# Attention scores by per-head differences accumulated in PSUM: key stacks, row maxima, score tiles, the last-keys operand and their constants

A Trainium2 kernel in raw Bass, reviewed for correctness before it was run.

## The reference

~~~python
import numpy as np
import jax
import jax.numpy as jnp
def _softmax(x, axis=-1):
    return jax.nn.softmax(x, axis=axis)
def _gelu(x):
    return jax.nn.gelu(x, approximate=True)
def _silu(x):
    return jax.nn.silu(x)
def _sigmoid(x):
    return jax.nn.sigmoid(x)
def _layernorm(x, axis=-1, eps=1e-05):
    m = jnp.mean(x, axis=axis, keepdims=True)
    v = jnp.var(x, axis=axis, keepdims=True)
    return (x - m) / jnp.sqrt(v + eps)
def _scatter_add(tgt, idx, src, axis=0):
    return tgt.at[idx].add(src)
def _segment_sum(src, seg, n):
    return jax.ops.segment_sum(src, seg, n)
kernel_name = 'mk_xattn_ffn_d1_seqx_r8_d8a6bd'
def setup_inputs(seed: int=0):
    np.random.seed(seed)
    _w = jnp.asarray
    def _rec_inputs():
        import jax
        import jax.numpy as jnp
        _rk = jax.random.key(seed)
        x = 7.22e-05 + 1 * jax.random.normal(jax.random.fold_in(_rk, 1), (4, 512, 128), jnp.float32)
        _lenS = 512 - jax.random.randint(jax.random.fold_in(_rk, 7), (4,), 0, max(1, 512 // 4) + 1, jnp.int32)
        _lenS2 = 154 - jax.random.randint(jax.random.fold_in(_rk, 8), (4,), 0, max(1, 154 // 4) + 1, jnp.int32)
        _ctx_1024P = jax.random.normal(jax.random.fold_in(_rk, 11), (4, 16, 128), jnp.float32)
        _ctx_1024c = jax.random.dirichlet(jax.random.fold_in(_rk, 511), 0.3 * jnp.ones((16,), jnp.float32), (4, 154))
        _ctx_1024t = jnp.einsum('bsk,bkd->bsd', _ctx_1024c, _ctx_1024P)
        _ctx_1024t = _ctx_1024t * jax.lax.rsqrt(jnp.mean(jnp.square(_ctx_1024t)) + 1e-12) * 0.953939
        ctx_1024 = 4.13588e-05 + 0.999923 * (_ctx_1024t + 0.3 * jax.random.normal(jax.random.fold_in(_rk, 611), (4, 154, 128), jnp.float32))
        _validS = jnp.arange(512)[None, :] < _lenS[:, None]
        _validS2 = jnp.arange(154)[None, :] < _lenS2[:, None]
        _causal = jnp.tril(jnp.ones((512, 512), dtype=bool))
        mask_SxS2_ik0 = jnp.where(jnp.broadcast_to(_validS2[0:1, :], (512, 154)), 0, 1).astype(jnp.int32)
        return (x, ctx_1024, mask_SxS2_ik0)
    x, ctx_1024, mask_SxS2_ik0 = _rec_inputs()
    def _L0_xattn_setup():
        import jax, jax.numpy as jnp
        import numpy as np
        D_MODEL = 128
        N_HEADS = 16
        D_K = D_MODEL // N_HEADS
        B, L = (4, 256)
        key = jax.random.key(seed)
        ks = jax.random.split(key, 12)
        s_in = 1.0 / np.sqrt(D_MODEL)
        inp = {'Q': jax.random.normal(ks[0], (B, L, D_MODEL), jnp.float32), 'K': jax.random.normal(ks[1], (B, L, D_MODEL), jnp.float32), 'V': jax.random.normal(ks[2], (B, L, D_MODEL), jnp.float32), 'attn_mask': jnp.tril(jnp.ones((L, L), jnp.int32)), 'Wq': jax.random.normal(ks[3], (D_MODEL, D_MODEL), jnp.float32) * s_in, 'bq': jnp.zeros((D_MODEL,), jnp.float32), 'Wk': jax.random.normal(ks[4], (D_MODEL, D_MODEL), jnp.float32) * s_in, 'bk': jnp.zeros((D_MODEL,), jnp.float32), 'Wv': jax.random.normal(ks[5], (D_MODEL, D_MODEL), jnp.float32) * s_in, 'bv': jnp.zeros((D_MODEL,), jnp.float32), 'Wo': jax.random.normal(ks[6], (D_MODEL, D_MODEL), jnp.float32) * s_in, 'bo': jnp.zeros((D_MODEL,), jnp.float32)}
        return inp
    _L0_xattn_all = _L0_xattn_setup()
    _L0_xattn_in = {k: v for k, v in _L0_xattn_all.items() if k in ('Wq', 'bq', 'Wk', 'bk', 'Wv', 'bv', 'Wo', 'bo')}
    del _L0_xattn_all
    def _L0_ffn_setup():
        import jax, jax.numpy as jnp
        import numpy as np
        B, T, D = (2, 128, 128)
        E = 16
        H = 256
        K = 2
        HS = H * 2
        key = jax.random.key(seed)
        ks = jax.random.split(key, 16)
        s = 0.02
        f32 = jnp.float32
        return {'x': jax.random.normal(ks[0], (B, T, D), f32), 'Wg': jax.random.normal(ks[1], (D, E), f32) * s, 'W1': jax.random.normal(ks[2], (E, D, H), f32) * s, 'b1': jax.random.normal(ks[3], (E, H), f32) * s, 'W11': jax.random.normal(ks[4], (E, D, H), f32) * s, 'b11': jax.random.normal(ks[5], (E, H), f32) * s, 'W2': jax.random.normal(ks[6], (E, H, D), f32) * s, 'b2': jax.random.normal(ks[7], (E, D), f32) * s, 'Ws1': jax.random.normal(ks[8], (D, HS), f32) * s, 'bs1': jax.random.normal(ks[9], (HS,), f32) * s, 'Ws11': jax.random.normal(ks[10], (D, HS), f32) * s, 'bs11': jax.random.normal(ks[11], (HS,), f32) * s, 'Ws2': jax.random.normal(ks[12], (HS, D), f32) * s, 'bs2': jax.random.normal(ks[13], (D,), f32) * s}
    _L0_ffn_all = _L0_ffn_setup()
    _L0_ffn_in = {k: v for k, v in _L0_ffn_all.items() if k in ('Wg', 'W1', 'b1', 'W11', 'b11', 'W2', 'b2', 'Ws1', 'bs1', 'Ws11', 'bs11', 'Ws2', 'bs2')}
    del _L0_ffn_all
    return {'x': x, 'ctx_1024': ctx_1024, 'mask_SxS2_ik0': mask_SxS2_ik0, 'L0_xattn_Wq': _L0_xattn_in['Wq'], 'L0_xattn_bq': _L0_xattn_in['bq'], 'L0_xattn_Wk': _L0_xattn_in['Wk'], 'L0_xattn_bk': _L0_xattn_in['bk'], 'L0_xattn_Wv': _L0_xattn_in['Wv'], 'L0_xattn_bv': _L0_xattn_in['bv'], 'L0_xattn_Wo': _L0_xattn_in['Wo'], 'L0_xattn_bo': _L0_xattn_in['bo'], 'L0_ffn_Wg': _L0_ffn_in['Wg'], 'L0_ffn_W1': _L0_ffn_in['W1'], 'L0_ffn_b1': _L0_ffn_in['b1'], 'L0_ffn_W11': _L0_ffn_in['W11'], 'L0_ffn_b11': _L0_ffn_in['b11'], 'L0_ffn_W2': _L0_ffn_in['W2'], 'L0_ffn_b2': _L0_ffn_in['b2'], 'L0_ffn_Ws1': _L0_ffn_in['Ws1'], 'L0_ffn_bs1': _L0_ffn_in['bs1'], 'L0_ffn_Ws11': _L0_ffn_in['Ws11'], 'L0_ffn_bs11': _L0_ffn_in['bs11'], 'L0_ffn_Ws2': _L0_ffn_in['Ws2'], 'L0_ffn_bs2': _L0_ffn_in['bs2']}
def reference(x, ctx_1024, mask_SxS2_ik0, L0_xattn_Wq, L0_xattn_bq, L0_xattn_Wk, L0_xattn_bk, L0_xattn_Wv, L0_xattn_bv, L0_xattn_Wo, L0_xattn_bo, L0_ffn_Wg, L0_ffn_W1, L0_ffn_b1, L0_ffn_W11, L0_ffn_b11, L0_ffn_W2, L0_ffn_b2, L0_ffn_Ws1, L0_ffn_bs1, L0_ffn_Ws11, L0_ffn_bs11, L0_ffn_Ws2, L0_ffn_bs2):
    import jax
    import jax.numpy as jnp
    def _L0_xattn_ref(Q, K, V, Wq, bq, Wk, bk, Wv, bv, Wo, bo, attn_mask):
        import jax, jax.numpy as jnp
        import numpy as np
        D_MODEL = 128
        N_HEADS = 16
        D_K = D_MODEL // N_HEADS
        B, L = (4, 256)
        Bq, Lq, D = Q.shape
        Lk = K.shape[1]
        q = (Q @ Wq.T + bq).reshape(Bq, Lq, N_HEADS, D_K).transpose(0, 2, 1, 3)
        k = (K @ Wk.T + bk).reshape(Bq, Lk, N_HEADS, D_K).transpose(0, 2, 1, 3)
        v = (V @ Wv.T + bv).reshape(Bq, Lk, N_HEADS, D_K).transpose(0, 2, 1, 3)
        scores = jnp.einsum('bhqd,bhkd->bhqk', q, k) / jnp.sqrt(jnp.float32(D_K))
        mask = attn_mask[None, None, :, :]
        scores = jnp.where(mask == 0, jnp.float32(-jnp.inf), scores)
        attn = jax.nn.softmax(scores, axis=-1)
        out = jnp.einsum('bhqk,bhkd->bhqd', attn, v)
        out = out.transpose(0, 2, 1, 3).reshape(Bq, Lq, D)
        return out @ Wo.T + bo
    def _L0_ffn_ref(x, Wg, W1, b1, W11, b11, W2, b2, Ws1, bs1, Ws11, bs11, Ws2, bs2):
        import jax, jax.numpy as jnp
        import numpy as np
        B, T, D = (2, 128, 128)
        E = 16
        H = 256
        K = 2
        HS = H * 2
        b, t, d = x.shape
        xf = x.reshape(b * t, d)
        n = xf.shape[0]
        logits = xf @ Wg
        _, topi = jax.lax.top_k(logits, K)
        mask = jnp.zeros((n, E), bool).at[jnp.arange(n)[:, None], topi].set(True)
        gates = jax.nn.softmax(jnp.where(mask, logits, -jnp.inf), axis=-1)
        y = jnp.zeros_like(xf)
        for e in range(E):
            h = jax.nn.silu(xf @ W1[e] + b1[e]) * (xf @ W11[e] + b11[e])
            y = y + (h @ W2[e] + b2[e]) * gates[:, e, None]
        z = jax.nn.silu(xf @ Ws1 + bs1) * (xf @ Ws11 + bs11) @ Ws2 + bs2
        return (y + z).reshape(b, t, d)
    x = x + _L0_xattn_ref(_layernorm(x, axis=-1), ctx_1024, ctx_1024, L0_xattn_Wq, L0_xattn_bq, L0_xattn_Wk, L0_xattn_bk, L0_xattn_Wv, L0_xattn_bv, L0_xattn_Wo, L0_xattn_bo, mask_SxS2_ik0)
    x = x + _L0_ffn_ref(_layernorm(x, axis=-1), L0_ffn_Wg, L0_ffn_W1, L0_ffn_b1, L0_ffn_W11, L0_ffn_b11, L0_ffn_W2, L0_ffn_b2, L0_ffn_Ws1, L0_ffn_bs1, L0_ffn_Ws11, L0_ffn_bs11, L0_ffn_Ws2, L0_ffn_bs2)
    return x
_drawn_inputs = setup_inputs
def setup_inputs(seed=0):
    import zlib
    import numpy as np
    out = dict(_drawn_inputs(seed))
    spreads = {'L0_xattn_bq': (0.0, 0.301),
     'L0_xattn_bk': (0.0, 2.0),
     'L0_xattn_bv': (0.0, 0.1),
     'L0_xattn_bo': (0.0, 0.1)}
    factors = {'L0_ffn_Wg': 4.531,
     'L0_ffn_W1': 8.0,
     'L0_ffn_b1': 8.0,
     'L0_ffn_W11': 8.0,
     'L0_ffn_b11': 8.0,
     'L0_ffn_W2': 8.0,
     'L0_ffn_b2': 18.719,
     'L0_ffn_Ws1': 5.557,
     'L0_ffn_bs1': 8.0,
     'L0_ffn_Ws11': 5.548,
     'L0_ffn_bs11': 8.0,
     'L0_ffn_Ws2': 5.498,
     'L0_ffn_bs2': 13.423}
    for name, (base, spread) in spreads.items():
        noise = np.random.default_rng([zlib.crc32(name.encode()), seed]).standard_normal(out[name].shape)
        drawn = base * np.exp(spread * noise) if base else spread * noise
        out[name] = jnp.asarray(drawn.astype(out[name].dtype))
    for name, factor in factors.items():
        out[name] = (out[name] * factor).astype(out[name].dtype)
    return out
~~~

## The kernel before

This version passed the check below.

Parts that the change does not touch are left out, as marked.

~~~python
from contextlib import ExitStack
import concourse.bass as bass
from concourse import mybir
ALU = mybir.AluOpType
ACT = mybir.ActivationFunctionType
AX = mybir.AxisListType
F32 = mybir.dt.float32
F32R = mybir.dt.float32r
BF16 = mybir.dt.bfloat16
I32 = mybir.dt.int32
U32 = mybir.dt.uint32
P = 128
B, S, D = 4, 512, 128
NH, DK = 16, 8
SK = 154
SKP = 160
SKM = SK + 2
NG, HG = 4, 4
NE, H = 16, 256
NX = 18
NT = B * S // P
QT = S // P
TOK = B * S
EPS = 1e-5
MASKED = -float(2 ** 100)
BIG = 1e30
TILES = 2 * TOK // P + NE
SLOTS = TILES * P
RUN = TILES - 1
SETTLED = NE + 2 * (TOK - S) // P
PIECES = tuple((QT * c, QT) for c in range(B - 1)) + ((NT - QT, QT // 2), (NT - QT // 2, QT // 2))
GROUPS = (0, 4, 5, 1, 6, 7, 2, 8, 9, 3, 10, 11)
FILL = 8
XW = D + 2
C_ID = 0
C_MQ = 128
C_MK = 129
C_SELM = 130
C_SELO = 134
C_EPS = 138
C_DESC = 139
C_UP = 155
C_T128 = 283
C_TILE = C_T128 + NE
C_SPARE = C_TILE + TILES
C_DEST = C_SPARE + TILES
C_QUAD = C_DEST + 2 * NT
C_ROW = C_QUAD + HG
C_FIRST = C_ROW + 1
C_LAST = C_FIRST + 1
C_END = C_LAST + 32
V_BQ, V_BK, V_B1, V_B11 = 0, 4, 8, 12
V_END = 16
CW = SKP + P
WE = 2 * H + 2 * D
WB = 2 * H + 4
WU = WB + D
RP = 5
RW = 8
RH = 3
RF = 8
class Chain:
    def __init__(self, eng, sem):
        self.eng, self.sem, self.base, self.i, self.per, self.k = eng, sem, 0, 0, 0, 0
    def then(self, ins):
        self.k += 1
        ins.then_inc(self.sem, 1)
        self.eng.wait_ge(self.sem, self.i * self.per + (self.base + self.k))
    def enter(self, i, per, first):
        self.base, self.i, self.per, self.k = self.base + self.k - first * per, i, per, 0
    def leave(self, end):
        assert self.k == self.per, (self.k, self.per)
        self.base, self.i, self.per, self.k = self.base + end * self.per, 0, 0, 0
def reach(eng, sem, i, per, k):
    if isinstance(i, int) and i * per + k <= 0:
        return
    eng.wait_ge(sem, i * per + k)
def first_of(i):
    return isinstance(i, int) and i == 0
# ... lines 80 to 83 left out
def build(nc, x, ctx_t, wq, wk, wv, wo, mask_q, mask_k, bias_cols, bv_rows, bo_rows, bs_rows, wg,
          w_shared, w_up, w_down, consts, out):
    stack = ExitStack()
    with stack:
        def sb(name, shape, dt=F32):
            return stack.enter_context(nc.sbuf_tensor(name, shape, dt))
        def sem(name):
            return stack.enter_context(nc.semaphore(name))
        slot_dram = nc.dram_tensor("slot_rows", (SLOTS, XW), F32, kind="Internal").ap()
        result_dram = nc.dram_tensor("result_rows", (SLOTS + 2 * TOK, D), F32, kind="Internal").ap()
        w_dram = nc.dram_tensor("w_biased", (NE, P, WU), F32, kind="Internal").ap()
# ... lines 95 to 126 left out
        def sa(name, shape, dt=F32):
            return attention.enter_context(nc.sbuf_tensor(name, shape, dt))
        bor = sa("bor", [P, D])
        wo_s, bvr, ctx_s = sa("wo_s", [P, D]), sa("bvr", [P, D]), sa("ctx_s", [P, B, CW])
        identb = sa("identb", [P, P], BF16)
        mq_b, mk_b = sa("mq_b", [P, QT, SKM], BF16), sa("mk_b", [P, S], BF16)
        wq_hi, wq_lo = sa("wq_hi", [P, NG * P], F32R), sa("wq_lo", [P, NG * P], F32R)
        wk_hi, wk_lo = sa("wk_hi", [P, NG * P], F32R), sa("wk_lo", [P, NG * P], F32R)
        wv_hi, wv_lo = sa("wv_hi", [P, D], F32R), sa("wv_lo", [P, D], F32R)
        mbq, mbk = sa("mbq", [P, NG]), sa("mbk", [P, NG])
        mpad = sa("mpad", [P, 2, QT, P])
        vx, vl = sa("vx", [P, NH, 32]), sa("vl", [P, NG, HG, 32])
        c_hi, c_lo = sa("c_hi", [P, CW], F32R), sa("c_lo", [P, CW], F32R)
        k_part, k_stack = sa("k_part", [P, 2, SKP], F32R), sa("k_stack", [P, 2, SKP])
        ks, ksl = sa("ks", [P, NH, SKP], F32R), sa("ksl", [P, NG, HG, 32], F32R)
        v_all = sa("v_all", [P, 2, D])
        q_part, qs = sa("q_part", [P, 2, S], F32R), sa("qs", [P, NG, S], F32R)
        setup = ExitStack()
        def ss(name, shape, dt=F32):
            return setup.enter_context(nc.sbuf_tensor(name, shape, dt))
        wq_raw, wk_raw, wv_raw = ss("wq_raw", [P, NG * P]), ss("wk_raw", [P, NG * P]), ss("wv_raw", [P, D])
        mq_raw, mk_raw = ss("mq_raw", [P, QT, SK], I32), ss("mk_raw", [P, S], I32)
        setup.close()
        pf = sa("pf", [P, RP, S])
        o_s = sa("o_s", [P, S])
        rinv = sa("rinv", [P, QT, HG])
        on = sa("on", [P, QT, D])
        attention.close()
# ... lines 155 to 162 left out
        f_s, f_h = sb("f_s", [P, 2, S]), sb("f_h", [P, RF, S])
        ps = stack.enter_context(nc.psum_tensor("ps", [P, 8, 512], F32))
        Q_, M_, KS_, ST_, O_, T_ = 0, 1, 2, 4, 6, 7
        AB_, SUM_ = 2, (0, 6)
        TX_, A_, B_, Y_ = 0, 2, 4, 6
        (ld_x, ld_c, ld_w, ld_m, ld_ctx, ld_b, zeroed, dve_step, cleared, scanned, consts_done, whi_done, ln_var, ln_std, ln_step, normed, turned_mm, turned_hi, turned_lo, lgt_mm,
         xn_done, xt_done, xhi_done, xlo_done, ctx_hi_done, ctx_split, k_mm,
         k_part_done, k_stack_done, ks_done, ksl_done, v_mm, v_done, rinv_done, vx_done, vl_done, q_mm,
         q_part_done, qs_done, smax_mm, max_done, mt_mm, qmax_done, st_mm, exp_done, pv_mm, os_done, ot_mm,
         on_done, ont_mm, ont_done, x1_mm, x1_done, w_split, lg_done, ex_in, ex_done, copied, sel_done,
         rank_mm, rank_read, slots_done, sent, tile_known, te_summed, te_mm, a_mm, b_mm, silu_done, h_done, w2_mm,
         x2_done, tx_mm, xgt_done, meta_done, gate_mm, lin_mm, esilu_done, eh_done,
         ey_mm, yo_done, out_done, stored, ld_wk, ld_wq, ld_xr, ld_cr, ld_wr, pool_cleared, bias_done, wlo_done, scaled, routing_set, wk_split, biased, w_kept, y_summed, ld_d, ln_eps, half_set, bo_added) = (sem(n) for n in (
            "ld_x ld_c ld_w ld_m ld_ctx ld_b zeroed dve_step cleared scanned "
            "consts_done whi_done ln_var ln_std ln_step normed turned_mm turned_hi turned_lo lgt_mm "
            "xn_done xt_done xhi_done xlo_done ctx_hi_done ctx_split k_mm k_part_done "
            "k_stack_done ks_done ksl_done v_mm v_done rinv_done vx_done vl_done q_mm q_part_done qs_done smax_mm "
            "max_done mt_mm qmax_done st_mm exp_done pv_mm os_done ot_mm on_done ont_mm ont_done x1_mm x1_done "
            "w_split lg_done ex_in ex_done copied sel_done rank_mm rank_read slots_done sent tile_known te_summed te_mm a_mm b_mm "
            "silu_done h_done w2_mm x2_done tx_mm xgt_done meta_done "
            "gate_mm lin_mm esilu_done eh_done ey_mm yo_done out_done stored ld_wk ld_wq ld_xr ld_cr ld_wr pool_cleared bias_done wlo_done scaled routing_set wk_split biased w_kept y_summed ld_d ln_eps half_set bo_added").split())
        ld_f = [sem(f"ld_f{par}") for par in range(2)]
        ld_g = [sem(f"ld_g{par}") for par in range(2)]
        ld_u = [sem(f"ld_u{r}") for r in range(RW)]
        ld_r = [sem(f"ld_r{i}") for i in range(len(PIECES))]
        returned = [sem(f"returned{r}") for r in range(4)]
        ident = cst[:, C_ID:C_ID + P]
        def up_weights(n):
            e = block_of(n)
            return wr[:, e, :] if e < NE else wu[:, rung(n) % RW, :]
        block = stack.enter_context(nc.Block())
        @block.sync
        def _(sp):
            sp.dma_start(xs[:, 0:QT, :], x[:, 0:QT, :]).then_inc(ld_x, 16)
            sp.dma_start(cst[:, :], consts).then_inc(ld_c, 16)
            sp.dma_start(wk_raw[:, :], wk).then_inc(ld_wk, 16)
            sp.dma_start(wq_raw[:, :], wq).then_inc(ld_wq, 16)
            sp.dma_start(vec[:, :], bias_cols).then_inc(ld_c, 16)
            sp.dma_start(ctx_s[:, 0:1, :], ctx_t[:, 0:1, :]).then_inc(ld_ctx, 16)
            sp.dma_start(mq_raw[:, :, :], mask_q).then_inc(ld_m, 16)
            sp.dma_start(mk_raw[:, :], mask_k).then_inc(ld_m, 16)
            for dst, src in ((wv_raw, wv), (bvr, bv_rows), (wg_s, wg)):
                sp.dma_start(dst[:, :], src).then_inc(ld_w, 16)
            sp.dma_start(xs[:, QT:NT, :], x[:, QT:NT, :]).then_inc(ld_xr, 16)
            sp.dma_start(ctx_s[:, 1:B, :], ctx_t[:, 1:B, :]).then_inc(ld_cr, 16)
            for dst, src in ((bor, bo_rows), (wo_s, wo)):
                sp.dma_start(dst[:, :], src).then_inc(ld_wr, 16)
            for e in range(2):
                sp.dma_start(w_raw[:, e, :], w_shared[e, :, :]).then_inc(ld_f[e], 16)
            sp.dma_start(bsr[:, :], bs_rows).then_inc(ld_b, 16)
            sp.dma_start(wd[:, :, :], w_down.rearrange("e p n -> p e n")).then_inc(ld_d, 16)
            sp.dma_start(wr[:, :, :], w_up.rearrange("e p n -> p e n")).then_inc(ld_d, 16)
            sp.wait_ge(pool_cleared, 1)
            sp.dma_start(slot_dram.rearrange("(p a s) n -> p a (s n)", p=P, s=FILL),
                         zero[:, :].unsqueeze(1).to_broadcast([P, TILES // FILL, FILL * XW])).then_inc(zeroed, 16)
            rows = slot_dram.rearrange("(g j p) n -> g p j n", p=P, j=4)
            def load_rows(g):
# ... lines 220 to 224 left out
            def load_weights(d):
                n = block_of(ring[d])
                e = sp.value_load(te[0:1, n:n + 1], min_val=0, max_val=NE - 1)
                if d >= RW:
                    sp.wait_ge(yo_done, ring[d - RW] + 1)
                sp.dma_start(wu[:, d % RW, :], w_dram[bass.ds(e, 1), :, :].rearrange("a p n -> (a p) n")
                             ).then_inc(ld_u[d % RW], 16)
            sp.wait_ge(biased, 16)
            sp.dma_start(w_dram.rearrange("e p n -> p e n"), wr[:, :, :]).then_inc(w_kept, 16)
            sp.wait_ge(w_kept, 16)
            sp.wait_ge(tile_known, 1)
            for d in range(RW):
# ... lines 237 to 259 left out
            for i, (t, count) in enumerate(PIECES):
                sp.wait_ge(out_done, i + 1)
                sp.dma_start(out[:, t:t + count, :], xs[:, t:t + count, :]).then_inc(stored, 16)
            sp.wait_ge(zeroed, 16)
            sp.wait_ge(stored, 16 * len(PIECES))
        @block.vector
        def _(dve):
# ... lines 267 to 319 left out
            def pick(b, step):
# ... lines 321 to 338 left out
                else:
                    dve.tensor_tensor(sel[:, cols, :], one1[:, cols, :], one2[:, cols, :], ALU.add).then_inc(sel_done, 1)
                    dve.tensor_tensor(m2[:, cols].unsqueeze(2), top[:, :, 1:2], top[:, :, 0:1], ALU.subtract).then_inc(ex_in, 1)
            def gates(b):
                dve.wait_ge(ex_done, b + 1)
# ... lines 344 to 346 left out
            def per_row(v):
                return v.unsqueeze(1).to_broadcast([P, QT, NE])
            def slots(b, step):
                tiles = slice(QT * b, QT * b + QT)
                if step == 0:
                    dve.wait_ge(routing_set, 6)
                    dve.wait_ge(rank_mm, b + 1)
                    link(dve.tensor_tensor(cum[:, b + 1, :], ps[:, M_, QT * NE:QT * NE + NE], cum[:, b, :], ALU.add))
# ... lines 355 to 360 left out
                elif step == 2:
                    link(dve.tensor_tensor(delta[:, b, :], nb[:, b + 1, :], nb[:, b, :], ALU.subtract))
                    dve.tensor_tensor_scan(end[:, b, :], delta[:, b, :], zero[:, 0:NE],
                                           end[:, b - 1, NE - 1:NE] if b else float(NE), ALU.add, ALU.add).then_inc(scanned, 1)
                    dve.wait_ge(rank_read, b + 1)
                    link(dve.tensor_tensor(piece[:, :, :], rank[:, :, :], per_row(thr[:, b, :]), ALU.is_ge))
# ... lines 367 to 400 left out
            for count, (hi, lo, raw) in enumerate(((wk_hi, wk_lo, wk_raw), (wq_hi, wq_lo, wq_raw))):
                dve.wait_ge(whi_done, count + 1)
                dve.tensor_tensor(lo[:, :], raw[:, :], hi[:, :].bitcast(F32), ALU.subtract).then_inc(wk_split, 1)
            dve.wait_ge(ld_c, 32)
            dve.tensor_scalar(mbk[:, :], vec[:, V_BK:V_BK + NG], cst[:, C_MK:C_MK + 1], None, ALU.mult)
            dve.tensor_scalar(mbq[:, :], vec[:, V_BQ:V_BQ + NG], cst[:, C_MQ:C_MQ + 1], None,
                              ALU.mult).then_inc(bias_done, 1)
            dve.tensor_copy(identb[:, :], ident)
            low_block(0)
# ... lines 410 to 417 left out
                    dve.memset(mpad[:, i, :, low + SK - P:low + SK - P + 1], MASKED)
                    dve.tensor_scalar(mpad[:, i, :, low:low + SK - P], mq_raw[:, :, P:SK], 0.0, MASKED, ALU.is_equal,
                                      ALU.mult)
            def other_lows():
                dve.wait_ge(whi_done, 4)
                for hi, lo, raw in ((wv_hi[:, :], wv_lo[:, :], wv_raw[:, :]),
                                    (wg_hl[:, 0:NE], wg_hl[:, NE:2 * NE], wg_s[:, :])):
                    last = dve.tensor_tensor(lo, raw, hi.bitcast(F32), ALU.subtract)
                last.then_inc(wlo_done, 1)
            def key_stack(b, m):
                reach(dve, k_part_done, b, 4, m + 1)
                reach(dve, ks_done, b, 16, 4 * m - 4)
                dve.scalar_tensor_tensor(out=k_stack[:, m % 2, :], in0=ps[:, Q_, 0:SKP],
                                         scalar=vec[:, V_BK + m % 4:V_BK + m % 4 + 1], in1=k_part[:, m % 2, :].bitcast(F32),
                                         op0=ALU.add, op1=ALU.subtract).then_inc(k_stack_done, 1)
            def q_stack(b, m):
                reach(dve, q_part_done, b, 4, m + 1)
                reach(dve, st_mm, b, 20, 5 * m + 5 - 20)
                dve.scalar_tensor_tensor(out=qs[:, m % 4, :], in0=ps[:, Q_, :],
                                         scalar=vec[:, V_BQ + m % 4:V_BQ + m % 4 + 1], in1=q_part[:, m % 2, :].bitcast(F32),
                                         op0=ALU.add, op1=ALU.subtract).then_inc(qs_done, 1)
            def row_max(b, m, q):
                for a in range(2):
                    reach(dve, smax_mm, b, 32, 8 * m + 2 * q + a + 1)
                    dve.tensor_reduce(mpad[:, m % 2, q, 96 + 2 * a:98 + 2 * a],
                                      ps[:, KS_ + a, 0:2 * SKM].rearrange("p (c k) -> p c k", c=2),
                                      AX.X, ALU.max, negate=True).then_inc(max_done, 1)
            def normalize(b, m):
                reach(dve, ot_mm, b, 4, m + 1)
                if m % 4 == 0:
                    reach(dve, ont_mm, b, 1, m // 4)
                o = ps[:, T_, :].rearrange("p (q j c) -> p q j c", q=QT, j=HG)
                dve.reciprocal(rinv[:, :, :], o[:, :, :, DK]).then_inc(rinv_done, 1)
                reach(dve, rinv_done, b, 4, m + 1)
                dve.tensor_tensor(on[:, :, 32 * (m % 4):32 * (m % 4) + 32].rearrange("p q (j d) -> p q j d", d=DK),
                                  o[:, :, :, 0:DK], rinv[:, :, :].unsqueeze(3).to_broadcast([P, QT, HG, DK]),
                                  ALU.mult).then_inc(on_done, 1)
            def value_rows(b, nb):
                reach(dve, v_mm, b, 1, nb + 1)
                reach(dve, vx_done, b, 4, 4 * nb)
                reach(dve, vl_done, b, 4, 4 * nb)
                dve.tensor_tensor(v_all[:, :, :], ps[:, M_, 0:2 * D].rearrange("p (a n) -> p a n", a=2),
                                  bvr[:, :].unsqueeze(1).to_broadcast([P, 2, D]), ALU.add).then_inc(v_done, 1)
            def add_attention(b, nb):
                reach(dve, x1_mm, b, 1, nb + 1)
                if b + nb == 0:
                    dve.wait_ge(bo_added, 16)
                tiles = bass.ds((b + nb) * QT, QT)
                dve.tensor_tensor(xs[:, tiles, :], ps[:, T_, :].rearrange("p (q d) -> p q d", q=QT), xs[:, tiles, :],
                                  ALU.add).then_inc(x1_done, 1)
            def batch(b):
                last = b == B - 1
                for g in range(NG):
# ... lines 471 to 477 left out
                    if b == 0 and g == 0:
                        dve.wait_ge(ld_xr, 16)
                        block_statistics(1)
                    if g == 3 and b:
# ... lines 482 to 557 left out
            def publish_tiles():
                dve.wait_ge(te_mm, 1)
                dve.tensor_copy(te[:, :], ps[0:1, M_, 0:TILES]).then_inc(tile_known, 1)
            last = B - 1
            gates(last - 1)
# ... lines 563 to 605 left out
            def hidden(n):
                dve.wait_ge(lin_mm, n + 1)
                if n >= RH:
                    dve.wait_ge(ey_mm, n - RH + 1)
                for c in range(2):
                    dve.wait_ge(esilu_done, 2 * n + c + 1)
                    cols = slice(P * c, P * c + P)
                    dve.scalar_tensor_tensor(out=e_h[:, n % RH, cols], in0=ps[:, B_ + n % 2, cols],
                                             scalar=up_weights(n)[:, 2 * H + 2 + c:2 * H + 3 + c], in1=e_s[:, n % 2, cols],
                                             op0=ALU.add, op1=ALU.mult).then_inc(eh_done, 1)
            def result(n):
                dve.wait_ge(ey_mm, n + 1)
                dve.wait_ge(meta_done, n // 4 + 1)
                if n >= 4:
                    dve.wait_ge(returned[n % 4], 16 * (n // 4))
                dve.tensor_tensor(y_b[:, n % 2, :], ps[:, Y_ + n % 2, 0:D], up_weights(n)[:, WB:WB + D],
                                  ALU.add).then_inc(y_summed, 1)
                dve.wait_ge(y_summed, n + 1)
                dve.tensor_scalar(yo[:, n % 4, :], y_b[:, n % 2, :], gate[:, n:n + 1], None,
                                  ALU.mult).then_inc(yo_done, 1)
            meta(0)
            for n in range(RUN + 2):
# ... lines 628 to 633 left out
            for i, (t, count) in enumerate(PIECES):
                dve.wait_ge(ld_r[i], 16)
                rows = xs[:, t:t + count, :]
                link(dve.tensor_tensor(rows, rows, xo[:, t:t + count, 0, :], ALU.add))
                dve.tensor_tensor(rows, rows, xo[:, t:t + count, 1, :], ALU.add).then_inc(out_done, 1)
        @block.gpsimd
        def _(pool):
            def key_stacks(b, m):
                reach(pool, k_stack_done, b, 4, m + 1)
                reach(pool, st_mm, b, 20, 5 * m + 5 - 20)
                for j in range(HG):
                    pool.tensor_scalar(ks[:, HG * (m % 4) + j, :], k_stack[:, m % 2, :],
                                       cst[:, C_SELM + j:C_SELM + j + 1],
                                       cst[:, C_SELO + j:C_SELO + j + 1], ALU.mult, ALU.add).then_inc(ks_done, 1)
                reach(pool, ks_done, b, 16, 4 * m + 4)
                pool.tensor_tensor(ksl[:, m % 4, :, :], ks[:, HG * (m % 4):HG * (m % 4) + HG, P:SKP].bitcast(F32),
                                   cst[:, C_LAST:C_LAST + 32].unsqueeze(1).to_broadcast([P, HG, 32]),
                                   ALU.add).then_inc(ksl_done, 1)
            def context_low(b):
                pool.wait_ge(ctx_hi_done, b + 1)
                pool.tensor_tensor(c_lo[:, :], ctx_s[:, b, :], c_hi[:, :].bitcast(F32), ALU.subtract).then_inc(ctx_split, 1)
            def values(b, m):
                reach(pool, v_done, b, 1, m // 4 + 1)
                reach(pool, pv_mm, b, 20, 5 * m + 5 - 20)
                cols = slice(32 * (m % 4), 32 * (m % 4) + 32)
                pool.tensor_copy(vx[:, HG * (m % 4):HG * (m % 4) + HG, 0:DK],
                                 v_all[:, 0, cols].rearrange("p (h d) -> p h d", d=DK)).then_inc(vx_done, 1)
                pool.tensor_tensor(vl[:, m % 4, :, 0:DK],
                                   v_all[:, 1, cols].rearrange("p (j d) -> p j d", d=DK),
                                   cst[:, C_QUAD:C_QUAD + HG].unsqueeze(2).to_broadcast([P, HG, DK]),
                                   ALU.mult).then_inc(vl_done, 1)
            def split_weights(e):
                pool.wait_ge(ld_f[e], 16)
# ... lines 667 to 669 left out
            def inverse_std(count, cols):
                pool.tensor_scalar(var[:, cols], mv[:, cols, 1], EPS, None, ALU.add).then_inc(ln_eps, 1)
                pool.wait_ge(ln_eps, count)
                pool.tensor_tensor(rstd[:, cols], var[:, cols], half[:, cols], ALU.pow).then_inc(ln_std, 1)
            def batch_inverse_std(b, nb):
                reach(pool, ln_var, b, 1, nb + 3)
                inverse_std(b + nb + 3, slice(0, QT))
            def send(c, pairs):
                pool.wait_ge(routing_set, 6)
                pool.wait_ge(slots_done, c + 1)
                pool.wait_ge(copied, c + 1)
# ... lines 681 to 685 left out
            def routing_constants():
                pool.tensor_copy(up_b[:, :], cst[:, C_UP:C_UP + P]).then_inc(routing_set, 1)
                pool.tensor_copy(q_last[:, 0, :], cst[:, C_TILE:C_TILE + NE]).then_inc(routing_set, 1)
                pool.tensor_copy(te_one[:, B:B + 1], cst[:, C_FIRST:C_FIRST + 1]).then_inc(routing_set, 1)
                pool.memset(one_b[:, :], 1.0).then_inc(routing_set, 1)
                for k in range(2):
                    pool.tensor_copy(xr[k][:, :, D + 1:D + 2],
                                     cst[:, C_DEST + NT * k:C_DEST + NT * k + NT].unsqueeze(2)).then_inc(routing_set, 1)
            def batch(b):
                last = b == B - 1
                for g in range(NG):
                    if b == 0 and g == 3:
                        pool.wait_ge(ld_wr, 32)
                        pool.wait_ge(xn_done, B)
                        pool.dma_start(xs[:, :, :], bor[:, :].unsqueeze(1).to_broadcast([P, NT, D]),
                                       accum_op=ALU.add).then_inc(bo_added, 16)
                    if b == 1 and g == 1:
                        pool.wait_ge(ld_b, 16)
                        pool.wait_ge(ld_d, 32)
                        pool.dma_start(wr[:, :, WB:WB + D], bsr[:, :].unsqueeze(1).to_broadcast([P, NE, D]),
                                       accum_op=ALU.add).then_inc(biased, 16)
                    if b == 1 and g == 0:
                        routing_constants()
# ... lines 709 to 719 left out
                    if g and b >= 2:
                        if g == 1 and b == 2:
                            pool.wait_ge(zeroed, 16)
                        send(b - 2, range(3 * g - 3, min(3 * g, 2 * QT)))
            pool.memset(zero[:, :], 0.0).then_inc(pool_cleared, 1)
            pool.memset(half[:, :], -0.5).then_inc(half_set, 1)
            pool.memset(vx[:, :, :], 0.0)
            pool.memset(vl[:, :, :, :], 0.0).then_inc(pool_cleared, 1)
            pool.wait_ge(ln_var, 1)
            pool.wait_ge(half_set, 1)
            inverse_std(1, slice(0, QT))
            pool.wait_ge(pool_cleared, 2)
            pool.wait_ge(ld_c, 32)
            pool.memset(vx[:, :, DK:DK + 1], 1.0)
            pool.tensor_copy(vl[:, :, :, DK:DK + 1], cst[:, C_QUAD:C_QUAD + HG].unsqueeze(1).unsqueeze(3).to_broadcast([P, NG, HG, 1])).then_inc(cleared, 1)
            context_low(0)
            key_stacks(0, 0)
# ... lines 737 to 752 left out
        def _(act):
# ... lines 754 to 853 left out
            high_block(0)
            act.wait_ge(bias_done, 1)
            k_hi(0, 0)
            q_hi(0, 0)
# ... lines 858 to 883 left out
            def x_group(g):
                act.wait_ge(tx_mm, g + 1)
                if g >= 2:
                    act.wait_ge(lin_mm, 4 * (g - 1))
                act.activation(x_t[:, g % 2, :], ps[:, TX_ + g % 2, :], ACT.Copy).then_inc(xgt_done, 1)
            def silu_tile(n):
                act.wait_ge(gate_mm, n + 1)
                for c in range(2):
                    if n >= 2:
                        act.wait_ge(eh_done, 2 * (n - 2) + c + 1)
                    cols = slice(P * c, P * c + P)
                    act.activation(e_s[:, n % 2, cols], ps[:, A_ + n % 2, cols], ACT.Silu,
                                   bias=up_weights(n)[:, 2 * H + c:2 * H + c + 1]).then_inc(esilu_done, 1)
            x_group(0)
            for n in range(RUN):
# ... lines 899 to 902 left out
        def _(pe):
            def split_mm(out_ap, w_hi_ap, w_lo_ap, m_hi_ap, m_lo_ap, start=True, stop=True):
                pe.matmul(out_ap, w_hi_ap, m_hi_ap, start=start, stop=False)
                pe.matmul(out_ap, w_hi_ap, m_lo_ap, start=False, stop=False)
# ... lines 907 to 914 left out
            def keep_clock(count):
                for i in range(count):
                    pe.matmul(ps[:, ST_, 0:P], zero[:, 0:P], zero[:, P:2 * P], start=True, stop=True)
            pe.wait_ge(pool_cleared, 1)
            keep_clock(14)
            pe.wait_ge(ld_c, 32)
            def keys(b, m):
                reach(pe, ctx_split, b, 1, m // 4 + 1)
                reach(pe, qs_done, b, 4, m)
                w = slice(P * (m % 4), P * (m % 4) + P)
                split_mm(ps[:, Q_, 0:SKP], wk_hi[:, w], wk_lo[:, w], c_hi[:, 0:SKP], c_lo[:, 0:SKP]).then_inc(k_mm, 1)
            def queries(b, m):
                reach(pe, k_stack_done, b, 4, m + 1)
                if b == 0 and m >= NG:
                    pe.wait_ge(xlo_done, m // 4 + 1)
                tok = bass.ds(b * S + m // 4 * S, S)
                w = slice(P * (m % 4), P * (m % 4) + P)
                split_mm(ps[:, Q_, :], wq_hi[:, w], wq_lo[:, w], x_hi[:, tok], x_lo[:, tok]).then_inc(q_mm, 1)
            def values(b, nb):
                reach(pe, qmax_done, b, 4, 4 * nb)
                reach(pe, lg_done, b, 1, nb - 1)
                for a, w in enumerate((slice(0, P), slice(SKP, SKP + P))):
                    last = split_mm(ps[:, M_, D * a:D * a + D], c_hi[:, w], c_lo[:, w], wv_hi[:, :], wv_lo[:, :])
                last.then_inc(v_mm, 1)
            def score_rows(b, m, q):
                reach(pe, qs_done, b, 4, m + 1)
                reach(pe, ks_done, b, 16, 4 * m + 4)
                for a in range(2):
                    reach(pe, max_done, b, 32, 8 * m + 2 * q + a - 1)
                    o = ps[:, KS_ + a, 0:2 * SKM].rearrange("p (c k) -> p c k", c=2)
                    h = HG * (m % 4) + 2 * a
                    pe.matmul(o, identb[:, :], mq_b[:, q:q + 1, :].to_broadcast([P, 2, SKM]), start=True, stop=False)
                    pe.matmul(o, qs[0:96, m % 4, P * q:P * q + P], ks[0:96, h:h + 2, 0:SKM],
                              start=False, stop=True).then_inc(smax_mm, 1)
            def turn_max(b, m):
                reach(pe, max_done, b, 32, 8 * m + 8)
                reach(pe, qmax_done, b, 4, m)
                reach(pe, v_done, b, 1, m // 4 + 1)
                if m % 4 == 0:
                    reach(pe, lg_done, b, 1, m // 4 - 1)
                if m % 4 == 1:
                    reach(pe, rank_read, b, 1, m // 4 - 1)
                for q in range(QT):
                    last = pe.transpose(ps[:, M_, P * q:P * q + P], mpad[:, m % 2, q, :], ident)
                last.then_inc(mt_mm, 1)
            def scores(b, m, t):
                n, g = 5 * m + t, m % 4
                reach(pe, exp_done, b, 20, n - 1)
                o = ps[:, ST_ + n % 2, :]
                if t == 0:
                    reach(pe, qmax_done, b, 4, m + 1)
                    reach(pe, ksl_done, b, 4, m + 1)
                    lhs = ksl[:, g, :, :]
                else:
                    pe.matmul(o, identb[:, :], mk_b[:, :], start=True, stop=False)
                    lhs = ks[:, HG * g + t - 1, 0:P]
                pe.matmul(o, lhs, qs[:, g, :], start=t == 0, stop=True).then_inc(st_mm, 1)
            def weighted(b, m, t):
                n, g = 5 * m + t, m % 4
                reach(pe, exp_done, b, 20, 5 * m + (1, 5, 5, 5, 5)[t])
                if t == 0:
                    reach(pe, os_done, b, 4, m)
                    reach(pe, vx_done, b, 4, m + 1)
                    reach(pe, vl_done, b, 4, m + 1)
                    last = pe.matmul(ps[:, O_, :], vl[:, g, :, :], pf[:, n % RP, :], start=True, stop=False,
                                     skip_group_check=True)
                else:
                    j = t - 1
                    last = pe.matmul(ps[32 * j:32 * j + 32, O_, :], vx[:, HG * g + j, :], pf[:, n % RP, :],
# ... lines 984 to 1015 left out
            def rank_rows(b):
                pe.wait_ge(routing_set, 6)
                pe.wait_ge(sel_done, b + 1)
                picks = sel[:, QT * b:QT * b + QT, :]
# ... lines 1020 to 1172 left out
            def up(n):
# ... lines 1174 to 1179 left out
                if n >= 2:
                    pe.wait_ge(esilu_done, 2 * (n - 1))
                for c in range(2):
                    last = pe.matmul(ps[:, A_ + n % 2, P * c:P * c + P], weights[:, P * c:P * c + P], rows,
                                     start=True, stop=True)
                last.then_inc(gate_mm, 1)
                if n >= 2:
                    pe.wait_ge(eh_done, 2 * (n - 1))
                for c in range(2):
                    last = pe.matmul(ps[:, B_ + n % 2, P * c:P * c + P], weights[:, H + P * c:H + P * c + P], rows,
                                     start=True, stop=True)
                last.then_inc(lin_mm, 1)
            def down(n, e):
                pe.wait_ge(eh_done, 2 * n + 2)
                if n >= 2:
                    pe.wait_ge(yo_done, n - 1)
                o = ps[:, Y_ + n % 2, 0:D]
                for c in range(2):
                    last = pe.matmul(o, e_h[:, n % RH, P * c:P * c + P],
                                     wd[:, bass.ds(e, 1), D * c:D * c + D].rearrange("p a n -> p (a n)"),
                                     start=c == 0, stop=c == 1)
                last.then_inc(ey_mm, 1)
            pe.wait_ge(x2_done, B - 1)
            turn_rows(0)
            second(3, (2, 3))
            pe.wait_ge(x2_done, B)
            pe.wait_ge(tile_known, 1)
            pe.wait_ge(ld_d, 32)
            experts = {0: expert_of(0)}
            for n in range(RUN + 2):
# ... lines 1210 to 1213 left out
                if 1 <= n < RUN:
                    experts[n] = expert_of(n)
                if n >= 2:
                    down(n - 2, experts.pop(n - 2))
def constants():
    import numpy as np
    c = np.zeros((P, C_END), np.float32)
    p = np.arange(P)
    c[:, C_ID:C_ID + P] = np.eye(P)
    c[:, C_MQ] = p // 32 == 1
    c[:, C_MK] = p // 32 == 2
    for j in range(HG):
        c[:, C_SELM + j] = (p < 96) & ((p % 32) // DK == j)
        c[:, C_SELO + j] = p == 96 + j
    c[:, C_EPS] = EPS
    for j in range(HG):
        c[:, C_QUAD + j] = p // 32 == j
    c[:, C_DESC:C_DESC + NE] = NE - np.arange(NE)
    c[:, C_UP:C_UP + P] = p[:, None] < p[None, :]
    e = np.arange(NE)
    c[:, C_T128:C_T128 + NE] = np.where(e > 0, P * e, -1)
    c[0:NE, C_FIRST] = e
    for i in range(32):
        c[96 + HG + min(i, SK - P), C_LAST + i] = 1
    c[:, C_TILE:C_TILE + TILES] = np.arange(TILES)
    c[:, C_SPARE:C_SPARE + TILES] = P * np.arange(TILES) + p[:, None]
    for k in range(2):
        c[:, C_DEST + NT * k:C_DEST + NT * k + NT] = SLOTS + 2 * (NT * p[:, None] + np.arange(NT)) + k
    c[:, C_ROW] = p
    return c
def kernel(x, ctx_1024, mask_SxS2_ik0, L0_xattn_Wq, L0_xattn_bq, L0_xattn_Wk, L0_xattn_bk, L0_xattn_Wv, L0_xattn_bv,
           L0_xattn_Wo, L0_xattn_bo, L0_ffn_Wg, L0_ffn_W1, L0_ffn_b1, L0_ffn_W11, L0_ffn_b11, L0_ffn_W2, L0_ffn_b2,
           L0_ffn_Ws1, L0_ffn_bs1, L0_ffn_Ws11, L0_ffn_bs11, L0_ffn_Ws2, L0_ffn_bs2):
    import numpy as np
    import concourse.bacc as bacc
    from concourse.bass_utils import run_bass_kernel_spmd
    def stacked(w):
        return np.tile(np.asarray(w).T.reshape(D, NG, 1, 32), (1, 1, 4, 1)).reshape(D, NG * P)
    def stacked_bias(v):
        return np.tile(np.asarray(v).reshape(NG, 1, 32), (1, 4, 1)).reshape(NG, P).T
# ... lines 1254 to 1266 left out
    b2 = np.tile(np.asarray(L0_ffn_b2).reshape(NE, 1, D), (1, P, 1))
    arrays = {
# ... lines 1269 to 1277 left out
        "bv_rows": np.tile(np.asarray(L0_xattn_bv), (P, 1)),
        "bo_rows": np.tile(np.asarray(L0_xattn_bo), (P, 1)),
        "bs_rows": np.tile(np.asarray(L0_ffn_bs2), (P, 1)),
# ... lines 1281 to 1288 left out
    aps = [nc.dram_tensor(name, a.shape, mybir.dt.from_np(a.dtype), kind="ExternalInput").ap()
           for name, a in arrays.items()]
    out = nc.dram_tensor("out", (P, NT, D), F32, kind="ExternalOutput").ap()
# ... lines 1292 to 1295 left out
~~~

## The change

Heads 2 and 3 of each group of four no longer reload the mask into PSUM. Their key stacks hold the difference from the head two places earlier, so one matmul added to the finished score of head 0 or 1 turns it into the score of head 2 or 3. The row-maximum pass is reordered so that each bank keeps one query tile across two steps, and the operand for the last 26 keys is built separately through `kl_part`, since `ks` no longer holds plain heads. Two zero matmuls in `turn_max` keep the tensor engine busy while it waits for the maxima.

~~~diff
--- before.py
+++ after.py
@@ -47,9 +47,10 @@
 C_QUAD = C_DEST + 2 * NT
 C_ROW = C_QUAD + HG
 C_FIRST = C_ROW + 1
 C_LAST = C_FIRST + 1
-C_END = C_LAST + 32
+C_HEAD = C_LAST + HG * 32
+C_END = C_HEAD + HG
 V_BQ, V_BK, V_B1, V_B11 = 0, 4, 8, 12
 V_END = 16
 CW = SKP + P
 WE = 2 * H + 2 * D
@@ -138,8 +139,9 @@
         vx, vl = sa("vx", [P, NH, 32]), sa("vl", [P, NG, HG, 32])
         c_hi, c_lo = sa("c_hi", [P, CW], F32R), sa("c_lo", [P, CW], F32R)
         k_part, k_stack = sa("k_part", [P, 2, SKP], F32R), sa("k_stack", [P, 2, SKP])
         ks, ksl = sa("ks", [P, NH, SKP], F32R), sa("ksl", [P, NG, HG, 32], F32R)
+        kl_part = sa("kl_part", [P, HG, 32])
         v_all = sa("v_all", [P, 2, D])
         q_part, qs = sa("q_part", [P, 2, S], F32R), sa("qs", [P, NG, S], F32R)
         setup = ExitStack()
         def ss(name, shape, dt=F32):
@@ -171,17 +173,17 @@
          q_part_done, qs_done, smax_mm, max_done, mt_mm, qmax_done, st_mm, exp_done, pv_mm, os_done, ot_mm,
          on_done, ont_mm, ont_done, x1_mm, x1_done, w_split, lg_done, ex_in, ex_done, copied, sel_done,
          rank_mm, rank_read, slots_done, sent, tile_known, te_summed, te_mm, a_mm, b_mm, silu_done, h_done, w2_mm,
          x2_done, tx_mm, xgt_done, meta_done, gate_mm, lin_mm, esilu_done, eh_done,
-         ey_mm, yo_done, out_done, stored, ld_wk, ld_wq, ld_xr, ld_cr, ld_wr, pool_cleared, bias_done, wlo_done, scaled, routing_set, wk_split, biased, w_kept, y_summed, ld_d, ln_eps, half_set, bo_added) = (sem(n) for n in (
+         ey_mm, yo_done, out_done, stored, ld_wk, ld_wq, ld_xr, ld_cr, ld_wr, pool_cleared, bias_done, wlo_done, scaled, routing_set, wk_split, biased, w_kept, y_summed, ld_d, ln_eps, half_set, kl_picked, bo_added) = (sem(n) for n in (
             "ld_x ld_c ld_w ld_m ld_ctx ld_b zeroed dve_step cleared scanned "
             "consts_done whi_done ln_var ln_std ln_step normed turned_mm turned_hi turned_lo lgt_mm "
             "xn_done xt_done xhi_done xlo_done ctx_hi_done ctx_split k_mm k_part_done "
             "k_stack_done ks_done ksl_done v_mm v_done rinv_done vx_done vl_done q_mm q_part_done qs_done smax_mm "
             "max_done mt_mm qmax_done st_mm exp_done pv_mm os_done ot_mm on_done ont_mm ont_done x1_mm x1_done "
             "w_split lg_done ex_in ex_done copied sel_done rank_mm rank_read slots_done sent tile_known te_summed te_mm a_mm b_mm "
             "silu_done h_done w2_mm x2_done tx_mm xgt_done meta_done "
-            "gate_mm lin_mm esilu_done eh_done ey_mm yo_done out_done stored ld_wk ld_wq ld_xr ld_cr ld_wr pool_cleared bias_done wlo_done scaled routing_set wk_split biased w_kept y_summed ld_d ln_eps half_set bo_added").split())
+            "gate_mm lin_mm esilu_done eh_done ey_mm yo_done out_done stored ld_wk ld_wq ld_xr ld_cr ld_wr pool_cleared bias_done wlo_done scaled routing_set wk_split biased w_kept y_summed ld_d ln_eps half_set kl_picked bo_added").split())
         ld_f = [sem(f"ld_f{par}") for par in range(2)]
         ld_g = [sem(f"ld_g{par}") for par in range(2)]
         ld_u = [sem(f"ld_u{r}") for r in range(RW)]
         ld_r = [sem(f"ld_r{i}") for i in range(len(PIECES))]
@@ -426,8 +428,9 @@
                 last.then_inc(wlo_done, 1)
             def key_stack(b, m):
                 reach(dve, k_part_done, b, 4, m + 1)
                 reach(dve, ks_done, b, 16, 4 * m - 4)
+                reach(dve, kl_picked, b, 4, m - 1)
                 dve.scalar_tensor_tensor(out=k_stack[:, m % 2, :], in0=ps[:, Q_, 0:SKP],
                                          scalar=vec[:, V_BK + m % 4:V_BK + m % 4 + 1], in1=k_part[:, m % 2, :].bitcast(F32),
                                          op0=ALU.add, op1=ALU.subtract).then_inc(k_stack_done, 1)
             def q_stack(b, m):
@@ -435,13 +438,14 @@
                 reach(dve, st_mm, b, 20, 5 * m + 5 - 20)
                 dve.scalar_tensor_tensor(out=qs[:, m % 4, :], in0=ps[:, Q_, :],
                                          scalar=vec[:, V_BQ + m % 4:V_BQ + m % 4 + 1], in1=q_part[:, m % 2, :].bitcast(F32),
                                          op0=ALU.add, op1=ALU.subtract).then_inc(qs_done, 1)
-            def row_max(b, m, q):
-                for a in range(2):
-                    reach(dve, smax_mm, b, 32, 8 * m + 2 * q + a + 1)
-                    dve.tensor_reduce(mpad[:, m % 2, q, 96 + 2 * a:98 + 2 * a],
-                                      ps[:, KS_ + a, 0:2 * SKM].rearrange("p (c k) -> p c k", c=2),
+            def row_max(b, m, step):
+                a = step % 2
+                for i in range(2):
+                    reach(dve, smax_mm, b, 32, 8 * m + 2 * step + i + 1)
+                    dve.tensor_reduce(mpad[:, m % 2, step // 2 * 2 + i, 96 + 2 * a:98 + 2 * a],
+                                      ps[:, KS_ + i, 0:2 * SKM].rearrange("p (c k) -> p c k", c=2),
                                       AX.X, ALU.max, negate=True).then_inc(max_done, 1)
             def normalize(b, m):
                 reach(dve, ot_mm, b, 4, m + 1)
                 if m % 4 == 0:
@@ -644,11 +648,15 @@
                 for j in range(HG):
                     pool.tensor_scalar(ks[:, HG * (m % 4) + j, :], k_stack[:, m % 2, :],
                                        cst[:, C_SELM + j:C_SELM + j + 1],
                                        cst[:, C_SELO + j:C_SELO + j + 1], ALU.mult, ALU.add).then_inc(ks_done, 1)
-                reach(pool, ks_done, b, 16, 4 * m + 4)
-                pool.tensor_tensor(ksl[:, m % 4, :, :], ks[:, HG * (m % 4):HG * (m % 4) + HG, P:SKP].bitcast(F32),
-                                   cst[:, C_LAST:C_LAST + 32].unsqueeze(1).to_broadcast([P, HG, 32]),
+                reach(pool, ksl_done, b, 4, m)
+                pool.tensor_tensor(kl_part[:, :, :], k_stack[:, m % 2, P:SKP].unsqueeze(1).to_broadcast([P, HG, 32]),
+                                   cst[:, C_HEAD:C_HEAD + HG].unsqueeze(2).to_broadcast([P, HG, 32]),
+                                   ALU.mult).then_inc(kl_picked, 1)
+                reach(pool, kl_picked, b, 4, m + 1)
+                pool.tensor_tensor(ksl[:, m % 4, :, :], kl_part[:, :, :],
+                                   cst[:, C_LAST:C_LAST + HG * 32].rearrange("p (j i) -> p j i", j=HG),
                                    ALU.add).then_inc(ksl_done, 1)
             def context_low(b):
                 pool.wait_ge(ctx_hi_done, b + 1)
                 pool.tensor_tensor(c_lo[:, :], ctx_s[:, b, :], c_hi[:, :].bitcast(F32), ALU.subtract).then_inc(ctx_split, 1)
@@ -935,26 +943,32 @@
                 reach(pe, lg_done, b, 1, nb - 1)
                 for a, w in enumerate((slice(0, P), slice(SKP, SKP + P))):
                     last = split_mm(ps[:, M_, D * a:D * a + D], c_hi[:, w], c_lo[:, w], wv_hi[:, :], wv_lo[:, :])
                 last.then_inc(v_mm, 1)
-            def score_rows(b, m, q):
+            def score_rows(b, m, step):
                 reach(pe, qs_done, b, 4, m + 1)
                 reach(pe, ks_done, b, 16, 4 * m + 4)
-                for a in range(2):
-                    reach(pe, max_done, b, 32, 8 * m + 2 * q + a - 1)
-                    o = ps[:, KS_ + a, 0:2 * SKM].rearrange("p (c k) -> p c k", c=2)
-                    h = HG * (m % 4) + 2 * a
-                    pe.matmul(o, identb[:, :], mq_b[:, q:q + 1, :].to_broadcast([P, 2, SKM]), start=True, stop=False)
+                a = step % 2
+                h = HG * (m % 4) + 2 * a
+                for i in range(2):
+                    q = step // 2 * 2 + i
+                    reach(pe, max_done, b, 32, 8 * m + 2 * step + i - 1)
+                    o = ps[:, KS_ + i, 0:2 * SKM].rearrange("p (c k) -> p c k", c=2)
+                    if a == 0:
+                        pe.matmul(o, identb[:, :], mq_b[:, q:q + 1, :].to_broadcast([P, 2, SKM]), start=True, stop=False,
+                                  skip_group_check=True)
                     pe.matmul(o, qs[0:96, m % 4, P * q:P * q + P], ks[0:96, h:h + 2, 0:SKM],
-                              start=False, stop=True).then_inc(smax_mm, 1)
+                              start=False, stop=True, skip_group_check=True).then_inc(smax_mm, 1)
             def turn_max(b, m):
-                reach(pe, max_done, b, 32, 8 * m + 8)
                 reach(pe, qmax_done, b, 4, m)
                 reach(pe, v_done, b, 1, m // 4 + 1)
                 if m % 4 == 0:
                     reach(pe, lg_done, b, 1, m // 4 - 1)
                 if m % 4 == 1:
                     reach(pe, rank_read, b, 1, m // 4 - 1)
+                for i in range(2):
+                    pe.matmul(ps[:, M_, 0:P], zero[:, 0:P], zero[:, P:2 * P], start=True, stop=True)
+                reach(pe, max_done, b, 32, 8 * m + 8)
                 for q in range(QT):
                     last = pe.transpose(ps[:, M_, P * q:P * q + P], mpad[:, m % 2, q, :], ident)
                 last.then_inc(mt_mm, 1)
             def scores(b, m, t):
@@ -965,11 +979,12 @@
                     reach(pe, qmax_done, b, 4, m + 1)
                     reach(pe, ksl_done, b, 4, m + 1)
                     lhs = ksl[:, g, :, :]
                 else:
-                    pe.matmul(o, identb[:, :], mk_b[:, :], start=True, stop=False)
+                    if t <= 2:
+                        pe.matmul(o, identb[:, :], mk_b[:, :], start=True, stop=False, skip_group_check=True)
                     lhs = ks[:, HG * g + t - 1, 0:P]
-                pe.matmul(o, lhs, qs[:, g, :], start=t == 0, stop=True).then_inc(st_mm, 1)
+                pe.matmul(o, lhs, qs[:, g, :], start=t == 0, stop=True, skip_group_check=True).then_inc(st_mm, 1)
             def weighted(b, m, t):
                 n, g = 5 * m + t, m % 4
                 reach(pe, exp_done, b, 20, 5 * m + (1, 5, 5, 5, 5)[t])
                 if t == 0:
@@ -1222,20 +1237,24 @@
     c[:, C_ID:C_ID + P] = np.eye(P)
     c[:, C_MQ] = p // 32 == 1
     c[:, C_MK] = p // 32 == 2
     for j in range(HG):
-        c[:, C_SELM + j] = (p < 96) & ((p % 32) // DK == j)
-        c[:, C_SELO + j] = p == 96 + j
+        c[:, C_HEAD + j] = (p < 96) & ((p % 32) // DK == j)
+        before = j - 2 if j >= 2 else -1
+        c[:, C_SELM + j] = c[:, C_HEAD + j] - ((p < 96) & ((p % 32) // DK == before))
+        c[:, C_SELO + j] = (p == 96 + j) * 1.0 - ((before >= 0) & (p == 96 + before))
     c[:, C_EPS] = EPS
     for j in range(HG):
         c[:, C_QUAD + j] = p // 32 == j
     c[:, C_DESC:C_DESC + NE] = NE - np.arange(NE)
     c[:, C_UP:C_UP + P] = p[:, None] < p[None, :]
     e = np.arange(NE)
     c[:, C_T128:C_T128 + NE] = np.where(e > 0, P * e, -1)
     c[0:NE, C_FIRST] = e
-    for i in range(32):
-        c[96 + HG + min(i, SK - P), C_LAST + i] = 1
+    for j in range(HG):
+        c[96 + j, C_LAST + 32 * j:C_LAST + 32 * j + 32] = 1
+        for i in range(32):
+            c[96 + HG + min(i, SK - P), C_LAST + 32 * j + i] = 1
     c[:, C_TILE:C_TILE + TILES] = np.arange(TILES)
     c[:, C_SPARE:C_SPARE + TILES] = P * np.arange(TILES) + p[:, None]
     for k in range(2):
         c[:, C_DEST + NT * k:C_DEST + NT * k + NT] = SLOTS + 2 * (NT * p[:, None] + np.arange(NT)) + k
~~~

## The check

The check is the build for the chip, then a run in the instruction-level simulator with its race detector on. The run must end, and the outputs must be finite and agree with the reference within bounds. The ways it can end:

A. it passes
B. a data race: two accesses to the same memory (SBUF, PSUM or DRAM) that nothing orders, a PSUM bank conflict among them
C. a semaphore race: a wait that different increments can meet, or an increment or clear that is not ordered with a wait and can change what the wait sees
D. deadlock or hang: instructions wait on each other for ever, whether the build finds the cycle, the simulator stops, or the run times out
E. NaN or inf turns up in an output or on the way
F. wrong values: finite, but they differ from the reference by more than the check allows
G. a read of memory that was never written or still holds another tile's data, or an access out of bounds
H. the build refuses the kernel: no space, an operand or instruction that the hardware rules do not allow, or a check of the builder such as low-precision accumulation
I. the chip stops the program with an error

## The review, before the run

**Score accumulation in ST_ (banks 4, 5).** `o = ps[:, ST_ + n % 2, :]` with `n = 5*m + t` puts t=1 and t=3 in one bank and t=2 and t=4 in the other. t=3 adds head 2 minus head 0, and t=4 adds head 3 minus head 1, which matches `before = j - 2`. `reach(pe, exp_done, b, 20, n - 1)` makes exp of tile n-2 finish before its bank is changed. The mask matmul at t<=2 has `start=True`. The written bits then stay set, because reads leave them alone and `stop` has no effect on them (the Trainium skill, "PSUM — Partial Sum Buffer"). `start=t == 0` therefore adds at t=3 and t=4. All these matmuls carry `skip_group_check`.

**Row maxima in KS_ (banks 2, 3).** Step s handles query tiles `s//2*2 + i` in bank `KS_ + i`, with `a = s % 2`. The event index is 8m+2s+i. PE waits for `max_done` 8m+2s+i-1, so event 8m+2s+i-2 on the same bank has been read. DVE waits for `smax_mm` 8m+2s+i+1. There are eight of each per m, as before. Columns `96 + 2*a` receive heads 2a and 2a+1. All four tiles and four heads are covered.

This needs no other writer of banks 2 to 5 between the paired steps. `f_s` and `f_h` are allocated after `attention.close()`, which orders nothing by itself but suggests that the shared FFN, which uses AB_=2, likely comes after the attention scores. The visible `keep_clock` call is at the start. The call sites are not shown.

**Key stacks.** `key_stack(m)` overwrites slot m%2, last used at m-2. It waits for `ks_done` 4m-4 and `kl_picked` m-1, which are exactly the counts after m-2. The single `kl_part` is rewritten after `ksl_done` reaches m and read after `kl_picked` reaches m+1. Each semaphore gets one increment per call, four per batch. `ksl` and `ks` slots are protected by `st_mm` 5m+5-20. Dropping Pool's own wait on `ks_done` is harmless: PE waits for it before the scores, and `st_mm` carries that back. No cycle appears.

**Constants.** `C_LAST` grows to 4×32 columns and `C_HEAD` follows it. `ksl` still has 1 on row 96+j and on row 100+min(i,26), at most 126. `C_SELO` gives +1 at 96+j and -1 at 96+j-2, so the earlier maximum is removed. `before = -1` matches no partition. Float minus bool is legal in numpy. `kl_part` is F32 and `ksl` is rounded to F32R once, as before.

**Numerics.** The rounded +k and -k cancel up to fp32 accumulation error, around 1e-6. Masked entries stay at -2^100, because adding a difference of tens does not change them. Rows 100 and up of `ks` are zero, so the mask rows of `qs` contribute nothing at t>=1.

**M_ (bank 1).** This is the place that deserves the least trust. The two zero matmuls write columns 0:128 before `reach(pe, max_done, b, 32, 8 * m + 8)`, where formerly that wait came first. Remaining protection is `qmax_done`, `v_done`, `lg_done` at m%4==0 and `rank_read` at m%4==1. `values` already wrote this bank under `lg_done`.

For routing, DVE reads `ps[:, M_, QT*NE:QT*NE+NE]`, columns 64 to 79, through `link`. `rank_read` covers that if DVE raises it after this read. The increment is in omitted lines. DVE's wait on it before using `rank` fits the kernel's same-engine pattern (`y_summed`, `rinv_done`), and `link` finishes the `cum` read first. If another engine raised it without having waited for this read, `rank_read` would leave the read unordered.

**Space.** `cst` grows by 400 bytes and `kl_part` takes 512 bytes per partition, which is small. Later overlays shift, but `kl_part`'s last read precedes `ksl_done`, which PE awaits. `zero` is only read after its memset.

Chances: A 80%, B 8%, C 1%, D 2%, E 1%, F 4%, G 1%, H 3%, I 0%.

Forecast: A

## The result

The version passed the check. It also gave the right result on a Trainium2 chip.

## Which parts matter

Each of these was run through the same check:

- the change without its part at lines 648 to 950 (from `reach(pool, ks_done, b, 16, 4 * m + 4)`) of the kernel before: deadlocked ("DeadlockException: Deadlock detected! / simulate(): machine quiescent with 43 timeline(s) still parked — deadlock: /   core 0 I-2188: parked on SemWait { wait: SyncWait { sync_type: semaphore, id: 128, ant_name: Some("k_stack_done"), wait_mode: sem_ge_imm, wait_value: Some(3), wait_reg: None }, receive_overhead_ns: 35 }")
- the change without its part at lines 957 to 971 (from `for q in range(QT):`) of the kernel before: failed with a data race ("RaceCondition: Single-core race (core 0) / WRITE(mpad) without proper synchronization with prior op READ(mpad) which is PE instruction #91, but this WRITE is only synchronized with PE instructions through #84. / Prior Instruction I-3679 :  PE Matmult out=[dt.float32@ps_set+768:[[4096, 128], [1, 128]]] in=[dt.float32@cst_set:[[565, 128], [1, 128]], dt.float32@mpad_set+768:[[1024, 128], [1, 128]]] start_tensor_calc=True stop_tensor_calc=True is_transpose=True tile_size=(128, 128) tile_position=(0, 0) ")

## Why

The check ended, found no race and accepted the values, and the chip also gave the right result. Two runs with a part left out bear on two of the new waits: one hangs without the increment that meets it, and leaving out the other is a race.

**The `kl_picked` handshake.** In code order, DVE's `key_stack` waits with `reach(dve, kl_picked, b, 4, m - 1)` and then increments `k_stack_done`. Pool's `key_stacks` waits for `k_stack_done` first and increments `kl_picked` later.

For b=0, the bound is -1 at m=0 and 0 at m=1, and `reach` skips both. At m=2 the bound is 1, which Pool's call for m=0 supplies. That call needs only `k_stack_done` 1, so the dependency points backwards and no cycle forms.

The first run removed Pool's increment and kept DVE's wait. The part left out also put back the old `score_rows` and the `max_done` wait at the top of `turn_max`. DVE therefore could not pass m=2, `k_stack_done` stayed at 2, and the reported wait for 3 was never met. Both PE's `queries` and Pool's `key_stacks` wait for that count at m=2, and the message does not say which one it names. The holder was a missing increment, not a circle.

**`mpad` and the moved wait.** `reach(pe, max_done, b, 32, 8 * m + 8)` left the top of `turn_max` and now stands just before the transposes. The second run took away the new wait while the old one was already gone. The part left out also held the zero matmuls and the changes in `scores`.

The detector then reported a write of `mpad` not ordered after PE's read at offset 768. That offset is slot 1 (512) plus query tile 2 (256), and `ps_set+768` is the same tile in bank `M_`. The write was tied to PE only through an earlier PE instruction, so the transpose could run before the maximum landed. The moved wait is what makes the transposes follow `row_max`.

**The zero matmuls in bank `M_`.** They now run before the `max_done` wait, so the waits on `qmax_done`, `v_done`, `lg_done` and `rank_read` must cover earlier readers of the bank. The full run raised no race, so these waits, together with any orders in omitted lines, sufficed in that run. Putting the zero matmuls before those waits would remove the visible protection (not run).

**The kept scores in PSUM.** In `scores`, `n = 5*m + t` puts t=1 and t=3 in one bank and t=2 and t=4 in the other. `reach(pe, exp_done, b, 20, n - 1)` lets the exponential of tile n-2 finish before its bank is changed. With `if t <= 2` on the mask and `start=t == 0`, t=3 and t=4 add to what is there. The Trainium skill, "PSUM — Partial Sum Buffer", says that only TensorE changes the written bits, so the read in between leaves the sum open to further adding. A `start=True` at t=3 would overwrite head 0's score, and only the difference would be left on top of whatever that matmul wrote. The second run did put the mask matmul with `start=True` back at t=3 and t=4, but it ended at the race, so it shows no values.

`score_rows` and `row_max` use the same index `8*m + 2*step + i`, the same bank `KS_ + i` and the same head pair `a = step % 2`. Changing only one of them would put maxima in the wrong places of `mpad`. The first run did pair the old `score_rows` with the new `row_max`, but it deadlocked, so it shows no values.

**Differences and the last keys.** Heads lie on disjoint partitions, so each nonzero `ks` entry below partition 96 for a later head is a rounded +k or -k, never a rounded sum. The earlier head's products therefore cancel apart from accumulation error. `C_SELO` also removes the earlier maximum on row `96 + before`.

`ksl` must hold plain heads, which is why it is now built from `k_stack` with `C_HEAD`. Reading it from `ks` would give heads 2 and 3 difference scores for the last keys. The first run restored that source but deadlocked first, so it does not show the values.

**Not settled.** Neither run isolates the arithmetic, the `skip_group_check` flags, the constants or the zero matmuls alone. The call sites and the place that raises `rank_read` are in omitted lines.

## On a chip

A simulator pass leaves open whether real PSUM keeps its written bits set between the head 0 or 1 matmul and the later head's matmul, and whether accesses that look ordered ever meet in one bank; the PSUM skill page says that wrong bits give wrong numbers without an error and that a collision ends with status 1004, though near the edge of the overlap a reader can get wrong data without the error. Here the chip run gave the right result, which supports both points for these inputs only.

## The review in hindsight

The forecast of A was right. One step that it rested on was the count of the new handshake: "It waits for `ks_done` 4m-4 and `kl_picked` m-1, which are exactly the counts after m-2", with "four per batch" and "No cycle appears". The first run confirms that this wait is live, since it deadlocks once the increment is gone.

The bank pairing by `n = 5*m + t` and the shared index of `score_rows` and `row_max` were also worked out with numbers and hold.

There is one real gap. The moved `max_done` wait was weighed only for bank `M_`, and `mpad` was never followed as a buffer from `row_max` to the transposes. The second run shows that this wait is what orders that buffer. The printed lines show the wait still standing directly before the `pe.transpose` loop, so the conclusion was unaffected.

## What to carry to other kernels

When a wait is moved past new instructions, list every buffer it protected and check that each use still follows it; here the moved `max_done` wait still had to precede the transposes of `mpad`, and dropping it was a race. When a change adds a semaphore, work out the first trip whose bound is above zero and name the earlier increment that meets it. When a PSUM result is read and later added to, check that no `start` falls on that bank in between and that the reader has finished before the next matmul.
